# A change to a kernel

A Trainium2 kernel in raw Bass. Each change is traced through the code before it is run; then its result is given, and at the end why.

## The inputs

From the reference program:

~~~python
kernel_name = 'mk_dlrm_tower_d1_rec_r8_dc2d2c'
~~~

The reference program's inputs, by name, type and shape:

~~~text
r_dense: float32 [512, 128]
ids: int32 [512, 26]
tbl_0: float32 [1250, 128]
tbl_1: float32 [125000, 128]
tbl_2: float32 [1250, 128]
tbl_3: float32 [1250, 128]
tbl_4: float32 [1000, 128]
tbl_5: float32 [1250, 128]
tbl_6: float32 [1250, 128]
tbl_7: float32 [1000, 128]
tbl_8: float32 [1000, 128]
tbl_9: float32 [1250, 128]
tbl_10: float32 [1250, 128]
tbl_11: float32 [1000, 128]
tbl_12: float32 [1000, 128]
tbl_13: float32 [12500, 128]
tbl_14: float32 [1250, 128]
tbl_15: float32 [1000, 128]
tbl_16: float32 [1250, 128]
tbl_17: float32 [1250, 128]
tbl_18: float32 [1250, 128]
tbl_19: float32 [12500, 128]
tbl_20: float32 [1000, 128]
tbl_21: float32 [1000, 128]
tbl_22: float32 [1000, 128]
tbl_23: float32 [12500, 128]
tbl_24: float32 [1250, 128]
tbl_25: float32 [1000, 128]
W_top1: float32 [479, 512]
b_top1: float32 [512]
W_top2: float32 [512, 256]
b_top2: float32 [256]
W_top3: float32 [256, 1]
~~~

## The kernel

This version passes the check below. Lines that stand in the diff are not repeated here, as marked.

~~~python
from contextlib import ExitStack
import concourse.bass as bass
from concourse import mybir
VOCABS = [1250, 125000, 1250, 1250, 1000, 1250, 1250, 1000, 1000, 1250, 1250, 1000, 1000, 12500, 1250, 1000,
          1250, 1250, 1250, 12500, 1000, 1000, 1000, 12500, 1250, 1000]
P = 128
B = 512
F = len(VOCABS)
HOT = [4, 7, 8, 11, 12, 15, 20, 21, 22, 25]
GATHERED = [f for f in range(F) if f not in HOT]
NH, NG = len(HOT), len(GATHERED)
V = F + 1
KH = 8
HP = P
KD = 6
RAW = 4
HALF = 64
# ... lines 18 to 53 stand in the diff
    ACT = mybir.ActivationFunctionType
    with ExitStack() as ctx:
        def sb(name, shape, dt=f32):
            return ctx.enter_context(nc.sbuf_tensor(name, shape, dt))
        def ps(name, shape):
            return ctx.enter_context(nc.psum_tensor(name, shape, f32))
        def sem(name):
            return ctx.enter_context(nc.semaphore(name))
        ids_sb = sb("ids_sb", [P, 2, CHUNKS], i32)
        rows = sb("rows", [P, CHUNKS], i32)
        gathered = sb("gathered", [P, CHUNKS, P])
        ident = sb("ident", [P, P])
        pick = sb("pick", [P, NH], f32r)
        hot_sb = sb("hot_sb", [HP, RAW, KH, P])
        hot_high = sb("hot_high", [HP, 2, KH, P], f32r)
        hot_low = sb("hot_low", [HP, 2, KH, P], f32r)
        hot_ids_sb = sb("hot_ids_sb", [NH, B], i32)
        hot_ids_r = sb("hot_ids_r", [P, B], f32r)
# ... lines 72 to 78 stand in the diff
        b1_sb = sb("b1_sb", [P, N1])
        w2_sb = sb("w2_sb", [P, N1, H2])
        b2_sb = sb("b2_sb", [P, N2])
        w3_sb = sb("w3_sb", [P, N2])
        h1_sb = sb("h1_sb", [P, N1, TILE])
        h2_sb = sb("h2_sb", [P, N2, TILE])
        y_sb = sb("y_sb", [1, B])
        found = ps("found", [P, 2, BANK])
        turned = ps("turned", [P, 2, BANK])
        early = ps("early", [P, 2, BANK])
        layers = ps("layers", [P, 2, BANK])
# ... lines 90 to 105 stand in the diff
        ident_zero = sem("ident_zero")
# ... lines 107 to 113 stand in the diff
        ids_spread = sem("ids_spread")
        high_ready = sem("high_ready")
        low_ready = sem("low_ready")
        onehot_dve = sem("onehot_dve")
        distance_ready = sem("distance_ready")
# ... lines 119 to 131 stand in the diff
        late_act = sem("late_act")
        h1_first = sem("h1_first")
        h1_second = sem("h1_second")
# ... lines 135 to 177 stand in the diff
        def _(sp):
            sp.dma_start(ids_sb[:, :, :], ids_and_base).then_inc(ids_in, 16)
            for f in range(NH):
# ... lines 181 to 189 stand in the diff
            sp.dma_start(b2_sb[:, :], b2).then_inc(small_in, 16)
            sp.dma_start(w3_sb[:, :], w3).then_inc(small_in, 16)
            sp.wait_ge(y_out, TILES)
            sp.dma_start(y, y_sb[:, :]).then_inc(stored, 16)
            sp.wait_ge(stored, 16)
        @block.gpsimd
        def _(pool):
            nc.gpsimd.memset(ident[:, :], 0.0).then_inc(ident_zero, 1)
            pool.wait_ge(ident_zero, 1)
            nc.gpsimd.affine_select(out=ident[:, :], in_=ident[:, :], compare_op=ALU.not_equal, fill=1.0,
                                    base=0, pattern=[[-1, P]], channel_multiplier=1).then_inc(ident_ready, 1)
            nc.gpsimd.iota(hot_rows[:, :], [[1, KH]], base=0, channel_multiplier=KH,
                           allow_small_or_imprecise_dtypes=True).then_inc(hot_rows_ready, 1)
            pool.wait_ge(rows_ready, 1)
            for c in range(CHUNKS):
                nc.gpsimd.indirect_dma_start(
                    gathered[:, c, :], None, table,
                    bass.IndirectOffsetOnAxis(rows[:, c:c + 1].bitcast(u32), 0),
                ).then_inc(landed[c], 16)
        @block.tensor
        def _(pe):
# ... lines 211 to 234 stand in the diff
                    pe.wait_ge(vecs_dve, groups - emptied_by_scalar(groups))
            def turn(group):
                if group >= 2:
                    emptied(group - 1)
                for c in range(group * GROUP, (group + 1) * GROUP):
                    pe.wait_ge(landed[c], 16)
# ... lines 241 to 368 stand in the diff
                else:
# ... lines 370 to 377 stand in the diff
            copy = nc.vector.tensor_copy
            def one_hot(f):
                if f:
                    dve.wait_ge(distance_ready, f + 1)
                else:
                    dve.wait_ge(ids_spread, 1)
                if f >= 2:
                    dve.wait_ge(found_ready, f - 1)
                n = KD // 2
                for k in (0, n):
                    nc.vector.tensor_tensor(
                        onehot[:, f % 2, k:k + n, :],
                        early[:, f % 2, :].unsqueeze(1).to_broadcast([HP, n, B]),
                        hot_rows[:, k:k + n].unsqueeze(2).to_broadcast([HP, n, B]), ALU.is_equal,
                    ).then_inc(onehot_dve, 1)
                dve.wait_ge(high_ready, f + 1)
                nc.vector.tensor_tensor(hot_low[:, f % 2, :, :], hot_sb[:, f % RAW, :, :],
                                        hot_high[:, f % 2, :, :].bitcast(f32), ALU.subtract).then_inc(low_ready, 1)
            def vectors(group):
                dve.wait_ge(turned_ready, group + 1)
# ... lines 398 to 448 stand in the diff
                return nc.scalar.activation(dst, src, ACT.Copy)
            def distances(f, bank):
                act.wait_ge(ids_spread, f + 2)
                if f:
                    act.wait_ge(onehot_act, f)
                for k in range(KD, KH):
                    last = nc.scalar.activation(distance[:, k - KD, :], bank, ACT.Abs,
                                                bias=hot_rows[:, k:k + 1], scale=-1.0)
                last.then_inc(distance_ready, 1)
            def one_hot(f):
                if f >= 2:
                    act.wait_ge(found_ready, f - 1)
                act.wait_ge(distance_ready, f + 1)
                nc.scalar.activation(onehot[:, f % 2, KD:KH, :], distance[:, :, :], ACT.Relu,
                                     bias=1.0, scale=-1.0).then_inc(onehot_act, 1)
            def high(f):
                act.wait_ge(hot_in[f], 16)
# ... lines 466 to 491 stand in the diff
            act.dma_start(hot_ids_sb[:, :], hot_ids).then_inc(hot_ids_in, 16)
            act.wait_ge(ident_ready, 1)
            copy(pick[:, :], ident[:, 0:NH])
            act.wait_ge(hot_ids_in, 16)
# ... lines 496 to 545 stand in the diff
    import concourse.bacc as bacc
# ... lines 547 to 566 stand in the diff
        hot_table[:VOCABS[f], i] = x[f"tbl_{f}"]
    arrays = {
        "table": np.concatenate([x[f"tbl_{f}"] for f in GATHERED]),
        "ids_and_base": np.ascontiguousarray(
            np.stack([chunked(x["ids"][:, GATHERED]), chunked(np.tile(first, (B, 1)))], axis=1)),
        "dense_t": np.ascontiguousarray(x["r_dense"].T),
        "hot_table": np.ascontiguousarray(hot_table.reshape(HP, KH, NH, P).transpose(0, 2, 1, 3)),
        "hot_ids": np.ascontiguousarray(x["ids"][:, HOT].T),
        "w1_pairs": w1_pairs,
        "w1_dense": np.ascontiguousarray(w1[n_pairs:]),
        "b1": np.ascontiguousarray(x["b_top1"].reshape(N1, P).T),
        "w2": np.ascontiguousarray(x["W_top2"].reshape(N1, P, H2).transpose(1, 0, 2)),
        "b2": np.ascontiguousarray(x["b_top2"].reshape(N2, P).T),
        "w3": np.ascontiguousarray(x["W_top3"].reshape(N2, P).T),
    }
    nc = bacc.Bacc("TRN2", target_bir_lowering=False, num_devices=1)
    aps = [nc.dram_tensor(name, a.shape, mybir.dt.from_np(a.dtype), kind="ExternalInput").ap()
           for name, a in arrays.items()]
    y = nc.dram_tensor("y", (1, B), mybir.dt.float32, kind="ExternalOutput").ap()
    program(nc, *aps, y)
    r = run_bass_kernel_spmd(nc, [arrays], core_ids=[0])
    return r.results[0]["y"].reshape(B, 1)
~~~

## The check

Each version is built for the chip and then run in the instruction-level simulator with its race detector on. The run must end, and the outputs must be finite and agree with the reference within bounds. A version can fail by a data race, a semaphore race, a deadlock, NaN or inf, wrong values, a read of memory that it has not written, or a refusal by the build. The simulator fills memory that was never written with NaN and refuses most reads of bytes that still belong to an earlier tile. The race detector takes semaphore waits and drains, with what follows from them, as order. Queue order serves between TensorE's matmuls and transposes, except in the row-tile case below; on another engine it does not order a compute instruction's write after an earlier compute instruction's read, whatever the distance. It also counts as data races, when nothing orders them, two engines on one PSUM bank and 32-partition quadrant, reads included; two matmuls from different row tiles of one tiling mode into one bank and quadrant; and two Pool instructions in which different Q7 cores both read or both write the same 16 partitions, the cores being counted from each operand's start partition. A wait on an engine's compute instruction covers its earlier compute instructions. Most reads of SBUF or PSUM bytes last written under another tensor's name are refused, padding included.

## Change 1, to the kernel above

~~~diff
--- before.py
+++ after.py
@@ -18,36 +18,30 @@
 TILE = 2 * HALF
 TILES = B // TILE
 LAST = TILES - 1
-CHUNKS = TILES * NG
+HALVES = B // HALF
+CHUNKS = B * NG // P
 GROUP = 4
 GROUPS = CHUNKS // GROUP
-EARLY_GROUPS = NH - 1
 QUAD = 32
 PER = HALF // 4
-LOW = 3
-SLOTS = (V - LOW) // 4
-COPIES = 2
-ROWS = V + COPIES
-DENSE = COPIES + NH
-FIRST = DENSE + 1
-LATE = 4
+RUN = 4
+TWICE = range(10, 16)
+EXTRA = len(TWICE)
+SIZE = V + EXTRA
+SLOTS = 5
+EARLY = 3
+QUAD_FIRST = (0, 5, 17, 22)
+SMALL = ((2, 11), (3, 14))
+MIDDLE = range(10, 18)
+LATE = [first + slot for first in QUAD_FIRST for slot in range(EARLY, SLOTS)]
+DENSE = 24
+HOT_AT = [v for v in range(V) if v not in MIDDLE and v not in LATE and v != DENSE]
 H1, H2 = 512, 256
 N1, N2 = H1 // P, H2 // P
 BANK = 512
-SCALAR_GROUPS = (0, 1, 2, 3, 4, 5, 6, 7, 10, 12, 14, 15)
+SCALAR_GROUPS = (0, 1, 3, 4, 6, 8, 10, 12, 14)
 def emptied_by_scalar(groups):
     return sum(g in SCALAR_GROUPS for g in range(groups))
-def groups_of(tile, fields):
-    return -(-(tile * NG + fields) // GROUP)
-def segments(group):
-    out = []
-    for i in range(GROUP):
-        tile, field = divmod(group * GROUP + i, NG)
-        if out and out[-1][0] == tile:
-            out[-1][2] += 1
-        else:
-            out.append([tile, field, 1, i * TILE])
-    return out
 def program(nc, table, ids_and_base, dense_t, hot_table, hot_ids, w1_pairs, w1_dense, b1, w2, b2, w3, y):
     f32, f32r, i32, u32 = mybir.dt.float32, mybir.dt.float32r, mybir.dt.int32, mybir.dt.uint32
     ALU = mybir.AluOpType
@@ -72,7 +66,8 @@
         hot_rows = sb("hot_rows", [HP, KH])
         onehot = sb("onehot", [HP, 2, KH, B], f32r)
         distance = sb("distance", [HP, KH - KD, B])
-        vecs = sb("vecs", [P, ROWS, B])
+        dense_sb = sb("dense_sb", [P, B])
+        vecs = sb("vecs", [P, B // RUN, SIZE, RUN])
         pairs = sb("pairs", [P, TILES, SLOTS, TILE])
         w1p_sb = sb("w1p_sb", [P, SLOTS, H1])
         w1d_sb = sb("w1d_sb", [P, H1])
@@ -90,16 +85,37 @@
         def dots(half):
             bank = (early, found)[half % 4 // 2][:, half % 2, :]
             return bank.rearrange("p (g c) -> p g c", c=QUAD)
-        late_dots = early[:, 0, 0:LATE * QUAD].rearrange("p (c g) -> p c g", g=QUAD)
+        late_dots = early[:, 0, 0:len(LATE) * PER].rearrange("p (q c g) -> p q c g", q=4, g=PER)
         h1_ps = [[layers[:, i // 2, i % 2 * TILE:(i % 2 + 1) * TILE] for i in range(N1)] for t in range(LAST)]
         h1_ps.append([early[:, 1, 0:TILE], turned[:, 0, 0:TILE], layers[:, 1, 0:TILE], layers[:, 0, 0:TILE]])
-        h2_ps = [[layers[:, o, 2 * TILE:3 * TILE] for o in range(N2)] for t in range(LAST)]
+        h2_ps = [[layers[:, 1, (2 + o) * TILE:(3 + o) * TILE] for o in range(N2)] for t in range(LAST)]
         h2_ps.append([found[:, o, 0:TILE] for o in range(N2)])
-        y_ps = [layers[0:1, 0, 3 * TILE:4 * TILE] for t in range(LAST)] + [turned[0:1, 1, 0:TILE]]
+        y_ps = [layers[0:1, 0, 2 * TILE:3 * TILE] for t in range(LAST)] + [turned[0:1, 1, 0:TILE]]
+        whole = vecs[:, :, :, :]
+        def vec_ap(sample, position, dims):
+            start = whole.offset + (sample // RUN * SIZE + EXTRA + position) * RUN + sample % RUN
+            return bass.AP(whole.tensor, start, [whole.ap[0]] + dims)
+        def rows_of(sample):
+            return vec_ap(sample, -EXTRA, [[RUN, QUAD]])
+        def all_of(sample):
+            return vec_ap(sample, 0, [[RUN, V]])
+        def late_of(sample):
+            return vec_ap(sample, LATE[0], [[17 * RUN, 2], [5 * RUN, 2], [RUN, 2]])
+        def one_vector(position, first, n):
+            return vecs[:, first // RUN:(first + n) // RUN, EXTRA + position, :]
+        def middle_part(half, position, n):
+            return vec_ap(half * HALF, position, [[SIZE * RUN, HALF // RUN], [RUN, n], [1, RUN]])
+        def late_part(half, a):
+            return vec_ap(half * HALF, LATE[4 * a], [[SIZE * RUN, HALF // RUN], [5 * RUN, 2], [RUN, 2], [1, RUN]])
+        def turned_part(group, first, dims):
+            bank = turned[:, group % 2, first * HALF:BANK]
+            return bass.AP(bank.tensor, bank.offset, [bank.ap[0], [RUN, HALF // RUN]] + dims + [[1, RUN]])
         ids_in = sem("ids_in")
         dense_in = sem("dense_in")
+        dense_out = sem("dense_out")
         hot_in = [sem(f"hot_in{f}") for f in range(NH)]
         hot_ids_in = sem("hot_ids_in")
+        w1d_in = sem("w1d_in")
         w1_in = sem("w1_in")
         w2_in = sem("w2_in")
         small_in = sem("small_in")
@@ -107,7 +123,7 @@
         ident_ready = sem("ident_ready")
         hot_rows_ready = sem("hot_rows_ready")
         hot_ids_zero = sem("hot_ids_zero")
-        pairs_zero = sem("pairs_zero")
+        late_zero = sem("late_zero")
         rows_ready = sem("rows_ready")
         landed = [sem(f"landed{c}") for c in range(CHUNKS)]
         pick_ready = sem("pick_ready")
@@ -119,13 +135,15 @@
         onehot_act = sem("onehot_act")
         found_ready = sem("found_ready")
         found_out = sem("found_out")
+        rest_ready = sem("rest_ready")
+        rest_out = sem("rest_out")
         turned_ready = sem("turned_ready")
         vecs_dve = sem("vecs_dve")
         vecs_act = sem("vecs_act")
         dots_ready = sem("dots_ready")
         late_ready = sem("late_ready")
-        low_dve = sem("low_dve")
-        low_act = sem("low_act")
+        base_dve = sem("base_dve")
+        base_act = sem("base_act")
         pairs_dve = sem("pairs_dve")
         pairs_act = sem("pairs_act")
         late_dve = sem("late_dve")
@@ -135,43 +153,44 @@
         h1_last = sem("h1_last")
         h1_act = sem("h1_act")
         h1_dve = sem("h1_dve")
-        h2_first = sem("h2_first")
-        h2_second = sem("h2_second")
+        h2_ready = sem("h2_ready")
         h2_act = sem("h2_act")
         h2_dve = sem("h2_dve")
         y_sum = sem("y_sum")
         y_out = sem("y_out")
         stored = sem("stored")
         def empty_turned(copy, group):
-            for tile, field, n, col in segments(group):
-                src = turned[:, group % 2, col:col + n * TILE].rearrange("p (f s) -> p f s", s=TILE)
-                last = copy(vecs[:, FIRST + field:FIRST + field + n, tile * TILE:(tile + 1) * TILE], src)
-            return last
-        def lift(engine, copy, half, quads, low_done, done):
+            half = group // 2
+            if group % 2 == 0:
+                copy(middle_part(half, -EXTRA, EXTRA), turned_part(group, 0, [[HALF, EXTRA]]))
+                return copy(middle_part(half, MIDDLE[0], len(MIDDLE)), turned_part(group, 0, [[HALF, len(MIDDLE)]]))
+            copy(late_part(half, 0), turned_part(group, 0, [[2 * HALF, 2], [HALF, 2]]))
+            return copy(late_part(half, 1), turned_part(group, 4, [[2 * HALF, 2], [HALF, 2]]))
+        def lift(engine, copy, half, quads, base_done, done):
             tile = half // 2
             src = dots(half)
-            n_rows, n_slots = (ROWS, SLOTS) if tile < LAST else (ROWS - LATE, SLOTS - 1)
+            n = SLOTS if half < HALVES - 1 else EARLY
             def samples(j):
                 at = half % 2 * HALF + j * PER
                 return slice(at, at + PER)
-            for q in range(4):
+            for q in (2, 3, 0, 1):
                 for j in quads:
-                    at = LOW - 1 + q
-                    cols = src[QUAD * j:QUAD * j + n_rows, :, at:at + 4 * (n_slots - 1) + 1:4]
-                    dst = pairs[QUAD * q:QUAD * q + n_rows, tile, 0:n_slots, samples(j)]
-                    last = copy(dst, cols.rearrange("p g t -> p t g"))
-                if q == 0:
-                    last.then_inc(low_done, 1)
-            engine.wait_ge(low_done, half + 1)
-            for j in quads:
-                cols = src[QUAD * j:QUAD * j + COPIES, :, 0:2]
-                last = copy(pairs[0:COPIES, tile, 0:2, samples(j)], cols.rearrange("p g t -> p t g"))
+                    cols = src[QUAD * j:QUAD * (j + 1), :, QUAD_FIRST[q]:QUAD_FIRST[q] + n]
+                    last = copy(pairs[QUAD * q:QUAD * (q + 1), tile, 0:n, samples(j)], cols.rearrange("p g t -> p t g"))
+                if q == 3:
+                    last.then_inc(base_done, 1)
+            engine.wait_ge(base_done, half + 1)
+            for q, first in SMALL:
+                for j in quads:
+                    cols = src[QUAD * j:QUAD * j + EXTRA, :, first:first + EARLY]
+                    last = copy(pairs[QUAD * q:QUAD * q + EXTRA, tile, 0:EARLY, samples(j)],
+                                cols.rearrange("p g t -> p t g"))
             last.then_inc(done, 1)
         def lift_late(copy, quads):
             for q in range(4):
                 for j in quads:
-                    dst = pairs[QUAD * q:QUAD * q + ROWS, LAST, SLOTS - 1, QUAD * j:QUAD * (j + 1)]
-                    last = copy(dst, late_dots[QUAD * j:QUAD * j + ROWS, q, :])
+                    dst = pairs[QUAD * q:QUAD * (q + 1), LAST, EARLY:SLOTS, HALF + j * PER:HALF + (j + 1) * PER]
+                    last = copy(dst, late_dots[QUAD * j:QUAD * (j + 1), q, :, :])
             return last
         block = ctx.enter_context(nc.Block())
         @block.sync
@@ -181,9 +200,9 @@
                 if f >= RAW:
                     sp.wait_ge(low_ready, f - RAW + 1)
                 sp.dma_start(hot_sb[:, f % RAW, :, :], hot_table[:, f, :, :]).then_inc(hot_in[f], 16)
-                if f == RAW - 1:
-                    sp.dma_start(vecs[:, DENSE, :], dense_t).then_inc(dense_in, 16)
-            sp.dma_start(w1d_sb[:, :], w1_dense).then_inc(w1_in, 16)
+                if f == 0:
+                    sp.dma_start(dense_sb[:, :], dense_t).then_inc(dense_in, 16)
+                    sp.dma_start(w1d_sb[:, :], w1_dense).then_inc(w1d_in, 16)
             sp.dma_start(w1p_sb[:, :, :], w1_pairs).then_inc(w1_in, 16)
             sp.dma_start(b1_sb[:, :], b1).then_inc(small_in, 16)
             sp.dma_start(w2_sb[:, :, :], w2).then_inc(w2_in, 16)
@@ -211,24 +230,28 @@
             def spread_ids(f, bank):
                 chosen = pick[:, f:f + 1].to_broadcast([P, HP])
                 nc.tensor.matmul(bank, chosen, hot_ids_r[:, :], start=True, stop=True).then_inc(ids_spread, 1)
-            def look_up(f):
+            def high_part(f, first, n):
+                for k in range(KH):
+                    if first == 0 and k in (0, KD // 2):
+                        pe.wait_ge(onehot_dve, 2 * f + (1 if k == 0 else 2))
+                    if first == 0 and k == KD:
+                        pe.wait_ge(onehot_act, f + 1)
+                    nc.tensor.matmul(found[:, f % 2, first:first + n], hot_high[:, f % 2, k, :],
+                                     onehot[:, f % 2, k, first:first + n], start=k == 0, stop=False)
+            def low_part(f, first, n):
+                for k in range(KH):
+                    last = nc.tensor.matmul(found[:, f % 2, first:first + n], hot_low[:, f % 2, k, :],
+                                            onehot[:, f % 2, k, first:first + n], start=False, stop=k == KH - 1)
+                return last
+            def look_up(f, n):
                 if f >= 2:
                     pe.wait_ge(found_out, f - 1)
                 pe.wait_ge(high_ready, f + 1)
-                for k in range(KH):
-                    if k in (0, KD // 2):
-                        pe.wait_ge(onehot_dve, 2 * f + (1 if k == 0 else 2))
-                    if k == KD:
-                        pe.wait_ge(onehot_act, f + 1)
-                    nc.tensor.matmul(found[:, f % 2, :], hot_high[:, f % 2, k, :], onehot[:, f % 2, k, :],
-                                     start=k == 0, stop=False)
+                high_part(f, 0, n)
                 if f + 2 < NH:
                     spread_ids(f + 2, early[:, f % 2, :])
                 pe.wait_ge(low_ready, f + 1)
-                for k in range(KH):
-                    last = nc.tensor.matmul(found[:, f % 2, :], hot_low[:, f % 2, k, :], onehot[:, f % 2, k, :],
-                                            start=False, stop=k == KH - 1)
-                last.then_inc(found_ready, 1)
+                low_part(f, 0, n).then_inc(found_ready, 1)
             def emptied(groups):
                 pe.wait_ge(vecs_act, emptied_by_scalar(groups))
                 if groups > emptied_by_scalar(groups):
@@ -241,128 +264,153 @@
                     at = c % GROUP * P
                     last = nc.tensor.transpose(turned[:, group % 2, at:at + P], gathered[:, c, :], ident[:, :])
                 last.then_inc(turned_ready, 1)
-            def dot_products(half):
-                tile = half // 2
-                n = ROWS if tile < LAST else ROWS - LATE
-                emptied(groups_of(tile, NG if tile < LAST else NG - LATE))
-                if half >= 4:
-                    pe.wait_ge(pairs_dve, half - 3)
-                    pe.wait_ge(pairs_act, half - 3)
+            def dot_products(half, first=0, n=PER):
+                if first == 0:
+                    emptied(2 * half + 2 if half < HALVES - 1 else 2 * half + 1)
+                    if half >= 4:
+                        pe.wait_ge(pairs_dve, half - 3)
+                        pe.wait_ge(pairs_act, half - 3)
                 bank = dots(half)
+                for g in range(first, first + n):
+                    for j in range(4):
+                        s = half * HALF + j * PER + g
+                        last = nc.tensor.matmul(bank[QUAD * j:QUAD * (j + 1), g, 0:V], rows_of(s), all_of(s),
+                                                start=True, stop=True)
+                if first + n == PER:
+                    last.then_inc(dots_ready, 1)
+            def late_dot_products():
+                pe.wait_ge(vecs_act, emptied_by_scalar(GROUPS) + 1)
+                pe.wait_ge(vecs_dve, GROUPS - emptied_by_scalar(GROUPS))
                 for g in range(PER):
                     for j in range(4):
-                        s = half * HALF + j * PER + g
-                        last = nc.tensor.matmul(bank[QUAD * j:QUAD * j + n, g, 0:n - COPIES - 1], vecs[:, 0:n, s],
-                                                vecs[:, COPIES + 1:n, s], start=True, stop=True)
-                last.then_inc(dots_ready, 1)
-            def late_dot_products():
-                emptied(GROUPS)
-                for g in range(QUAD):
-                    for j in range(4):
-                        s = LAST * TILE + j * QUAD + g
-                        last = nc.tensor.matmul(late_dots[QUAD * j:QUAD * j + ROWS, :, g], vecs[:, 0:ROWS, s],
-                                                vecs[:, ROWS - LATE:ROWS, s], start=True, stop=True)
+                        s = (HALVES - 1) * HALF + j * PER + g
+                        out = late_dots[QUAD * j:QUAD * (j + 1), :, :, g].rearrange("p q c -> p (q c)")
+                        last = nc.tensor.matmul(out, rows_of(s), late_of(s), start=True, stop=True)
                 last.then_inc(late_ready, 1)
-            def dense_part(t, i):
-                nc.tensor.matmul(h1_ps[t][i], w1d_sb[:, i * P:(i + 1) * P],
-                                 vecs[:, DENSE, t * TILE:(t + 1) * TILE], start=True, stop=False)
+            def dense_part(t, i, start=True):
+                nc.tensor.matmul(h1_ps[t][i], w1d_sb[:, i * P:(i + 1) * P], dense_sb[:, t * TILE:(t + 1) * TILE],
+                                 start=start, stop=False, skip_group_check=True)
             def pairs_part(t, i, slots):
                 for s in slots:
                     last = nc.tensor.matmul(h1_ps[t][i], w1p_sb[:, s, i * P:(i + 1) * P], pairs[:, t, s, :],
-                                            start=False, stop=s == SLOTS - 1)
+                                            start=False, stop=s == SLOTS - 1, skip_group_check=True)
                 return last
             def lifted(halves):
                 pe.wait_ge(pairs_dve, halves)
                 pe.wait_ge(pairs_act, halves)
-            def first_layer(t):
+            def first_layer(t, i):
+                if i == 0:
+                    if t:
+                        pe.wait_ge(h1_act, t)
+                    if t >= 2:
+                        pe.wait_ge(y_out, t - 1)
+                if i == 2 and t:
+                    pe.wait_ge(h2_dve, t)
                 if t:
-                    pe.wait_ge(h2_act, t)
-                    pe.wait_ge(h2_dve, t)
-                else:
-                    pe.wait_ge(w1_in, 32)
-                if t >= 2:
-                    pe.wait_ge(y_out, t - 1)
-                dense_part(t, 0)
-                dense_part(t, 2)
-                lifted(2 * t + 2)
-                pairs_part(t, 0, range(SLOTS))
-                dense_part(t, 1)
-                pairs_part(t, 1, range(SLOTS)).then_inc(h1_first, 1)
-                pairs_part(t, 2, range(SLOTS))
-                dense_part(t, 3)
-                pairs_part(t, 3, range(SLOTS)).then_inc(h1_second, 1)
+                    dense_part(t, i)
+                if i == 0:
+                    lifted(2 * t + 2)
+                last = pairs_part(t, i, range(SLOTS))
+                if i == 1:
+                    last.then_inc(h1_first, 1)
+                if i == 3:
+                    last.then_inc(h1_second, 1)
             def second_part(t, o, i):
                 return nc.tensor.matmul(h2_ps[t][o], w2_sb[:, i, o * P:(o + 1) * P], h1_sb[:, i, :],
                                         start=i == 0, stop=i == N1 - 1)
             def second_layer(t):
                 pe.wait_ge(h1_act, t + 1)
                 pe.wait_ge(h1_dve, t + 1)
-                for i in range(N1):
-                    last = second_part(t, 1, i)
-                last.then_inc(h2_second, 1)
-                if t:
-                    pe.wait_ge(y_out, t)
-                for i in range(N1):
-                    last = second_part(t, 0, i)
-                last.then_inc(h2_first, 1)
+                for o in range(N2):
+                    for i in range(N1):
+                        last = second_part(t, o, i)
+                last.then_inc(h2_ready, 1)
             def third_layer(t):
-                pe.wait_ge(h2_act, t + 1)
+                if t < LAST:
+                    pe.wait_ge(h1_act, min(t + 2, LAST))
+                else:
+                    pe.wait_ge(h2_act, 1)
+                if t < LAST:
+                    pe.wait_ge(h2_dve, t + 1)
                 nc.tensor.matmul(y_ps[t], w3_sb[:, 0:1], h2_sb[:, 0, :], start=True, stop=False)
-                pe.wait_ge(h2_dve, t + 1)
+                if t == LAST:
+                    pe.wait_ge(h2_dve, t + 1)
                 nc.tensor.matmul(y_ps[t], w3_sb[:, 1:2], h2_sb[:, 1, :], start=False, stop=True).then_inc(y_sum, 1)
             pe.wait_ge(pick_ready, 1)
             spread_ids(0, early[:, 0, :])
-            spread_ids(0, layers[:, 0, :])
+            spread_ids(0, found[:, 1, :])
             spread_ids(1, early[:, 1, :])
-            for f in range(NH):
-                look_up(f)
-                if f >= 1:
-                    turn(f - 1)
             pe.wait_ge(dense_in, 16)
+            pe.wait_ge(w1d_in, 16)
+            dense_part(0, 0)
+            dense_part(0, 1, start=False)
+            dense_part(0, 2)
+            dense_part(0, 3, start=False)
+            for f in range(NH - 1):
+                look_up(f, B)
+                if f >= 2:
+                    turn(f - 2)
+            look_up(NH - 1, B // 2)
+            turn(7)
+            pe.wait_ge(dense_out, 1)
             pe.wait_ge(found_out, NH)
             dot_products(0)
+            high_part(NH - 1, B // 2, B // 2)
             dot_products(1)
+            low_part(NH - 1, B // 2, B // 2).then_inc(rest_ready, 1)
             dot_products(2)
-            dot_products(3)
+            turn(8)
+            pe.wait_ge(w1_in, 16)
+            first_layer(0, 0)
+            pe.wait_ge(rest_out, 1)
+            dot_products(3, 0, PER // 2)
+            first_layer(0, 1)
+            dot_products(3, PER // 2, PER // 2)
+            first_layer(0, 2)
             turn(9)
-            first_layer(0)
-            turn(10)
+            first_layer(0, 3)
+            dot_products(4)
             pe.wait_ge(w2_in, 16)
             second_layer(0)
+            first_layer(1, 0)
+            turn(10)
+            first_layer(1, 1)
+            first_layer(1, 2)
             turn(11)
-            first_layer(1)
+            first_layer(1, 3)
             pe.wait_ge(small_in, 48)
-            pe.wait_ge(h1_act, 2)
             third_layer(0)
-            dot_products(4)
             dot_products(5)
             second_layer(1)
             turn(12)
-            first_layer(2)
+            first_layer(2, 0)
+            first_layer(2, 1)
             turn(13)
-            turn(14)
-            pe.wait_ge(h1_act, 3)
+            first_layer(2, 2)
+            first_layer(2, 3)
             third_layer(1)
             dot_products(6)
+            second_layer(2)
+            turn(14)
+            dense_part(LAST, 0)
             dot_products(7)
-            second_layer(2)
+            dense_part(LAST, 1)
+            pe.wait_ge(h2_dve, LAST)
+            dense_part(LAST, 2)
+            third_layer(2)
             turn(15)
-            dense_part(LAST, 0)
-            dense_part(LAST, 1)
             lifted(2 * TILES)
-            pairs_part(LAST, 0, range(SLOTS - 1))
-            pairs_part(LAST, 1, range(SLOTS - 1))
-            third_layer(2)
+            pairs_part(LAST, 0, range(EARLY))
+            pairs_part(LAST, 1, range(EARLY))
             late_dot_products()
-            dense_part(LAST, 2)
-            pairs_part(LAST, 2, range(SLOTS - 1))
+            pairs_part(LAST, 2, range(EARLY))
             pe.wait_ge(y_out, LAST)
             dense_part(LAST, 3)
-            pairs_part(LAST, 3, range(SLOTS - 1))
+            pairs_part(LAST, 3, range(EARLY))
             pe.wait_ge(late_dve, 1)
             pe.wait_ge(late_act, 1)
             for i in range(N1):
-                pairs_part(LAST, i, (SLOTS - 1,)).then_inc(h1_last, 1)
+                pairs_part(LAST, i, range(EARLY, SLOTS)).then_inc(h1_last, 1)
             for i in range(N1):
                 if i % 2 == 0:
                     pe.wait_ge(h1_act, LAST + 1 + i // 2)
@@ -370,8 +418,7 @@
                     pe.wait_ge(h1_dve, LAST + 1 + i // 2)
                 first = second_part(LAST, 0, i)
                 second = second_part(LAST, 1, i)
-            first.then_inc(h2_first, 1)
-            second.then_inc(h2_second, 1)
+            second.then_inc(h2_ready, 1)
             third_layer(LAST)
         @block.vector
         def _(dve):
@@ -398,51 +445,62 @@
                 empty_turned(copy, group).then_inc(vecs_dve, 1)
             def products(half):
                 dve.wait_ge(dots_ready, half + 1)
-                lift(dve, copy, half, (0, 1), low_dve, pairs_dve)
+                lift(dve, copy, half, (0, 1), base_dve, pairs_dve)
             def rectify(t, i):
                 return nc.vector.tensor_scalar(h1_sb[:, i, :], h1_ps[t][i], b1_sb[:, i:i + 1], 0.0, ALU.add, ALU.max)
             def hidden(t):
                 dve.wait_ge(h1_second, t + 1)
                 rectify(t, 2)
                 rectify(t, 3).then_inc(h1_dve, 1)
-            def second_hidden(t):
-                dve.wait_ge(h2_second, t + 1)
-                nc.vector.tensor_scalar(h2_sb[:, 1, :], h2_ps[t][1], b2_sb[:, 1:2], 0.0,
-                                        ALU.add, ALU.max).then_inc(h2_dve, 1)
+            def second_hidden(t, outputs):
+                dve.wait_ge(h2_ready, t + 1)
+                for o in outputs:
+                    last = nc.vector.tensor_scalar(h2_sb[:, o, :], h2_ps[t][o], b2_sb[:, o:o + 1], 0.0,
+                                                   ALU.add, ALU.max)
+                last.then_inc(h2_dve, 1)
             nc.vector.memset(hot_ids_r[:, :].bitcast(f32), 0.0).then_inc(hot_ids_zero, 1)
-            nc.vector.memset(pairs[:, 0:2, :, :], 0.0).then_inc(pairs_zero, 1)
+            for a in range(2):
+                nc.vector.memset(late_part(HALVES - 1, a), 0.0).then_inc(late_zero, 1)
             dve.wait_ge(ids_in, 16)
             nc.vector.tensor_tensor(rows[:, :], ids_sb[:, 0, :], ids_sb[:, 1, :], ALU.add).then_inc(rows_ready, 1)
             dve.wait_ge(hot_rows_ready, 1)
             for f in range(NH):
                 one_hot(f)
-            nc.vector.memset(pairs[:, 2:4, :, :], 0.0).then_inc(pairs_zero, 1)
-            vectors(8)
-            dve.wait_ge(pairs_zero, 2)
+                if f in (6, 9):
+                    vectors(f - 4)
+            dve.wait_ge(dense_in, 16)
+            copy(one_vector(DENSE, 0, B), dense_sb[:, :].rearrange("p (n r) -> p n r", r=RUN)).then_inc(dense_out, 1)
+            vectors(7)
             products(0)
             products(1)
+            dve.wait_ge(rest_ready, 1)
+            copy(one_vector(HOT_AT[NH - 1], B // 2, B // 2),
+                 found[:, (NH - 1) % 2, B // 2:B].rearrange("p (n r) -> p n r", r=RUN)).then_inc(rest_out, 1)
             products(2)
             products(3)
             vectors(9)
             dve.wait_ge(small_in, 48)
             hidden(0)
-            second_hidden(0)
+            products(4)
+            second_hidden(0, range(N2))
             vectors(11)
             hidden(1)
-            products(4)
             products(5)
-            second_hidden(1)
+            second_hidden(1, range(N2))
+            vectors(13)
             hidden(2)
-            vectors(13)
             products(6)
-            second_hidden(2)
+            second_hidden(2, range(N2))
             products(7)
+            dve.wait_ge(turned_ready, GROUPS)
+            dve.wait_ge(dots_ready, HALVES)
+            copy(late_part(HALVES - 1, 1), turned_part(GROUPS - 1, 4, [[2 * HALF, 2], [HALF, 2]])).then_inc(vecs_dve, 1)
             dve.wait_ge(late_ready, 1)
             lift_late(copy, (0, 1)).then_inc(late_dve, 1)
             for i in (1, 3):
                 dve.wait_ge(h1_last, i + 1)
                 rectify(LAST, i).then_inc(h1_dve, 1)
-            second_hidden(LAST)
+            second_hidden(LAST, (1,))
         @block.scalar
         def _(act):
             def copy(dst, src):
@@ -466,26 +524,22 @@
                 if f >= 2:
                     act.wait_ge(found_ready, f - 1)
                 copy(hot_high[:, f % 2, :, :], hot_sb[:, f % RAW, :, :]).then_inc(high_ready, 1)
-            def keep_found(f):
+            def keep_found(f, n):
                 act.wait_ge(found_ready, f + 1)
-                if f < COPIES:
-                    copy(vecs[:, f, :], found[:, f % 2, :])
-                copy(vecs[:, COPIES + f, :], found[:, f % 2, :]).then_inc(found_out, 1)
+                copy(one_vector(HOT_AT[f], 0, n),
+                     found[:, f % 2, 0:n].rearrange("p (n r) -> p n r", r=RUN)).then_inc(found_out, 1)
             def vectors(group):
                 act.wait_ge(turned_ready, group + 1)
                 empty_turned(copy, group).then_inc(vecs_act, 1)
             def products(half):
                 act.wait_ge(dots_ready, half + 1)
-                lift(act, copy, half, (2, 3), low_act, pairs_act)
+                lift(act, copy, half, (2, 3), base_act, pairs_act)
             def rectify(t, i):
                 return nc.scalar.activation(h1_sb[:, i, :], h1_ps[t][i], ACT.Relu, bias=b1_sb[:, i:i + 1])
             def hidden(t):
                 act.wait_ge(h1_first, t + 1)
                 rectify(t, 0)
                 rectify(t, 1).then_inc(h1_act, 1)
-            def second_hidden(t):
-                act.wait_ge(h2_first, t + 1)
-                nc.scalar.activation(h2_sb[:, 0, :], h2_ps[t][0], ACT.Relu, bias=b2_sb[:, 0:1]).then_inc(h2_act, 1)
             def result(t):
                 act.wait_ge(y_sum, t + 1)
                 copy(y_sb[0:1, t * TILE:(t + 1) * TILE], y_ps[t]).then_inc(y_out, 1)
@@ -496,50 +550,50 @@
             act.wait_ge(hot_ids_zero, 1)
             copy(hot_ids_r[0:NH, :], hot_ids_sb[:, :]).then_inc(pick_ready, 1)
             act.wait_ge(hot_rows_ready, 1)
-            distances(0, layers[:, 0, :])
+            distances(0, found[:, 1, :])
+            high(0)
             one_hot(0)
-            high(0)
             distances(1, early[:, 1, :])
             for f in range(NH):
                 if f + 1 < NH:
                     high(f + 1)
                     one_hot(f + 1)
                 if f >= 1:
-                    keep_found(f - 1)
-                if f >= 2:
-                    vectors(f - 2)
+                    keep_found(f - 1, B)
+                if f >= 3 and f - 3 in SCALAR_GROUPS:
+                    vectors(f - 3)
                 if f + 2 < NH:
                     distances(f + 2, early[:, f % 2, :])
-            keep_found(NH - 1)
-            act.wait_ge(pairs_zero, 2)
+            keep_found(NH - 1, B // 2)
             products(0)
             products(1)
+            vectors(8)
             products(2)
             products(3)
             act.wait_ge(small_in, 48)
             hidden(0)
+            products(4)
             vectors(10)
-            second_hidden(0)
             hidden(1)
             result(0)
-            products(4)
             products(5)
-            second_hidden(1)
             vectors(12)
             hidden(2)
-            vectors(14)
             result(1)
             products(6)
-            second_hidden(2)
+            vectors(14)
             products(7)
-            vectors(15)
+            act.wait_ge(turned_ready, GROUPS)
+            act.wait_ge(dots_ready, HALVES)
+            copy(late_part(HALVES - 1, 0), turned_part(GROUPS - 1, 0, [[2 * HALF, 2], [HALF, 2]])).then_inc(vecs_act, 1)
             result(2)
             act.wait_ge(late_ready, 1)
             lift_late(copy, (2, 3)).then_inc(late_act, 1)
             for i in (0, 2):
                 act.wait_ge(h1_last, i + 1)
                 rectify(LAST, i).then_inc(h1_act, 1)
-            second_hidden(LAST)
+            act.wait_ge(h2_ready, LAST + 1)
+            nc.scalar.activation(h2_sb[:, 0, :], h2_ps[LAST][0], ACT.Relu, bias=b2_sb[:, 0:1]).then_inc(h2_act, 1)
             result(LAST)
 def kernel(**inputs):
     import numpy as np
@@ -547,20 +601,28 @@
     from concourse.bass_utils import run_bass_kernel_spmd
     x = {name: np.asarray(a) for name, a in inputs.items()}
     def chunked(a):
-        return a.reshape(TILES, TILE, NG).transpose(0, 2, 1).reshape(CHUNKS, P).T
+        by_half = a.reshape(HALVES, HALF, NG).transpose(0, 2, 1)
+        return by_half.reshape(CHUNKS, P).T
     first = np.cumsum([0] + [VOCABS[f] for f in GATHERED[:-1]]).astype(np.int32)
     w1 = x["W_top1"]
-    ref_number = [f + 1 for f in HOT] + [0] + [f + 1 for f in GATHERED]
+    ref_number = [0] * V
+    for fields, positions in ((HOT, HOT_AT), (GATHERED, list(MIDDLE) + LATE)):
+        for f, v in zip(fields, positions):
+            ref_number[v] = f + 1
     pair_row = {pair: r for r, pair in enumerate(zip(*np.triu_indices(V, k=1)))}
+    row_vector = list(TWICE) + list(range(QUAD - EXTRA))
     w1_pairs = np.zeros((P, SLOTS, H1), w1.dtype)
-    for m in range(1, V):
-        for n in range(m):
-            if m < LOW:
-                at = (n, m - 1)
-            else:
-                slot, quad = divmod(m - LOW, 4)
-                at = (QUAD * quad + COPIES + n, slot)
-            w1_pairs[at] = w1[pair_row[tuple(sorted((ref_number[n], ref_number[m])))]]
+    placed = set()
+    for slot in range(SLOTS):
+        for quad, first_column in enumerate(QUAD_FIRST):
+            small = dict(SMALL).get(quad) if slot < EARLY else None
+            for row, n in enumerate(row_vector):
+                m = first_column + slot if small is None or row >= EXTRA else small + slot
+                pair = tuple(sorted((ref_number[n], ref_number[m])))
+                if n != m and pair not in placed:
+                    placed.add(pair)
+                    w1_pairs[QUAD * quad + row, slot] = w1[pair_row[pair]]
+    assert len(placed) == V * F // 2
     n_pairs = V * F // 2
     hot_table = np.zeros((HP * KH, NH, P), w1.dtype)
     for i, f in enumerate(HOT):
~~~

### Trace

1. The diff, in order.
- Constants: HALVES=8, CHUNKS=512*16/128=64, GROUPS=16, RUN=4, SIZE=27+6=33, SLOTS=5, EARLY=3, QUAD_FIRST, SMALL, MIDDLE, LATE, DENSE=24, HOT_AT, SCALAR_GROUPS.
- Buffers: dense_sb; vecs becomes [P,128,33,4]; pairs has 5 slots.
- PSUM views: late_dots, h2_ps, y_ps, and hand-built APs.
- Semaphores: dense_out, w1d_in, late_zero, rest_ready/rest_out, base_*, h2_ready.
- empty_turned, lift and lift_late are rewritten; the sync, tensor, vector and scalar schedules and the host packing change.

2. Positions. LATE = [3,4,8,9,20,21,25,26]. MIDDLE is 10..17, DENSE is 24. HOT_AT = 0,1,2,5,6,7,18,19,22,23: ten, equal to NH. MIDDLE plus LATE is 16, equal to NG. late_of starts at 3 with steps 17, 5, 1: 3,4,8,9,20,21,25,26, which matches. rows_of has 32 positions: six copies of 10..15, then 0..25; row_vector agrees.

3. Space. vecs is 128*33*4*4=67584 B (before 29*512*4=59392 B), dense_sb adds 2048, gathered stays 32768. pairs goes from 4*6*128*4=12288 to 4*5*128*4=10240, and w1p_sb from 12288 to 10240. In bytes: ids_sb 512, rows 256, gathered 32768, ident 512, pick 40, hot_sb 4*8*128*4=16384, hot_high 8192, hot_low 8192, hot_ids_sb 2048, hot_ids_r 2048, hot_rows 32, onehot 2*8*512*4=32768, distance 4096, dense_sb 2048, vecs 67584, pairs 10240, w1p 10240, w1d 2048, b1 16, w2 4096, b2 8, w3 8, h1 2048, h2 1024, y 2048. The sum is 209256 B. The limit is about 208 KiB; about 3,600 B remain. Rounding each of the few small tensors up to 32 B adds less than 100 B, so it fits.

4. Gather layout. Chunk c covers two fields of one half; a half has 8 chunks, hence groups 2h and 2h+1. Group 2h holds fields 0..7 as 64-column blocks, stored at MIDDLE; TWICE takes the first six. Group 2h+1 holds LATE fields. late_part(a) covers LATE[4a], with steps 5 and 1: 3,4,8,9, then 20,21,25,26. turned_part strides 2*HALF and HALF match. AP rank: partition plus [4,16],[64,2]... turned_part for late is partition, [4,16],[128,2],[64,2],[1,4]: five dims, four of them free.

5. Is that rank legal? The Trainium skill describes the ISA operand as start address and a 4-D tensor layout of step/num pairs, with the partitions carried apart. Four free dims therefore likely fit; and late_part has the same rank. For a memset of late_part the same holds. middle_part has three free dims. Order of dims agrees on both sides: 16 × 2 × 2 × 4. All steps stay within the row: 132*16 of 16896.

6. tensor_copy dtype: fp32 source in PSUM to fp32 SBUF. Matmul operands rows_of and all_of step 4 elements along the free dim; partition dim is whole.ap[0]. rows_of(sample) is 32 columns, output partitions QUAD*j..+32, so column tile j. all_of has 27 columns, output g,0:27 of a 32-column slot. PER=16, so 16*32=512 fills a bank. Each matmul has start=True in its own quadrant; this clears bits, and no accumulation there is open. In dots banks, early/found only.

7. Initialised reads. all_of(s) for halves 0..6 needs positions 0..26: hot by keep_found, middle, late by groups, dense by copy. For half 7, group 15 is not landed at dot_products(7); late positions are zeroed by two memsets. Does anything order those memsets before PE reads and before the last copies? PE waits vecs_dve counts later on DVE, and a wait on an engine's compute instruction covers its earlier compute instructions. The ACT copy of late_part(7,0) waits dots_ready 8, which follows PE's wait on DVE work. Closed through dots_ready. The DVE copy likewise waits dots_ready.

8. Hot vectors: keep_found(f) increments found_out. keep_found(9, 256) writes the first 256 samples, halves 0..3. dots(3) reads samples 192..255. The rest copy (samples 256..511) is awaited by rest_out before dot_products(3). All eight copied halves are covered.

9. Bank use in look_up(9): found[:,1,:]. dot_products(0) → early 0, (1) → early 1, (2) → found 0, (3) → found 1. high_part(9,256,256) in found 1 uses start=True at k=0 after keep_found(9) read columns 0:256; found_out NH was awaited before. The bits cleared belong to finished sums. Onehot waits are skipped for first≠0, but those counts were already met. low_part(9, rest) is on the same bank; between them dot_products(1) targets early 1. DVE's rest copy reads found 1 after rest_ready; dot_products(3) waits rest_out. No engine conflict there: ACT's keep_found(9) is done before high_part. hot_high[:,1] and onehot[:,1] are not rewritten after f=9.

10. early banks before dots(0): early 0 last held spread ids f=8, early 1 f=9; DVE one_hot(9) and ACT distances(9) read them. PE waited onehot_dve 20 and onehot_act 10 in look_up(9). onehot_act follows distance_ready. Closed.

11. Startup: spread_ids(0, found[:,1,:]) as the ACT copy of distance. look_up(1) writes found 1 with start; needs ACT distances(0) read done. look_up(0) waits onehot_act 1, which follows ACT's distances(0). Spread order: ids_spread 1 = early 0, 2 = found 1, 3 = early 1. distances(f) waits f+2: 2, 3. DVE one_hot(0) waits ids_spread 1, and one_hot(1) waits distance_ready 2, after ids_spread 3. The two readers of early 1 are kept apart. ACT now runs high(0) before one_hot(0); high(0) waits hot_in[0] only. Fine.

12. h1_ps for tile 0: layers bank 0 holds i=0,1, bank 1 holds i=2,3. dense_part(0,0) start=True clears the whole bank's bits; dense_part(0,1,start=False) overwrites on clear bits. Does the written region of i=1 have clear bits? Clearing covers the full bank, so yes. dense_part(0,2) and (0,3) likewise. pairs_part then accumulates with start=False, no other start in layers before it: first_layer(0,·) skips dense_part for t=0. Good. second_layer(0) writes layers 1 columns 256..511 with start=True after first_layer(0,3). h1 i=2,3 are then finished; it waits h1_dve 1.

13. Tile 1: first_layer(1,0) waits h1_act 1, dense_part start=True in layers 0, pairs complete; (1,1) start=True clears bits of (1,0), finished. Bank 0 holds y at columns 256..383. ACT reads of layers 0: hidden(0) done by h1_act 1. third_layer(0) writes y in layers 0 after first_layer(1,1) posts h1_first; ACT hidden(1) reads layers 0, and third_layer(0) waits h1_act min(2,3)=2. first_layer(1,2) waits h2_dve 1: DVE's reading of layers 1 over. third_layer(0) also waits h2_dve 1.

14. result(0) reads layers 0 after y_sum 1. PE next touches layers 0 at first_layer(2,0): h1_act 2, y_out 1. Good. third_layer(1) waits h1_act min(3,3)=3, h2_dve 2. h1 for LAST is elsewhere: dense_part(3,0) → early 1, (3,1) → turned 0, (3,2) → layers 1, (3,3) → layers 0. third_layer(2): h1_act 3, h2_dve 3; result(2) reads layers 0; dense_part(3,3) waits y_out 3. dense_part(3,2) waits h2_dve 3. Good.

15. dense_part(3,0) → early 1 between turn(14) and dot_products(7). dots(5) used early 1 (half 5: 5%4//2=0, bank 1). Lifts of half 5 must be read: no wait at dense_part itself. dot_products(6) waited pairs_dve/act 3 only. Other cover: second_layer(2) waits h1_act 3 and h1_dve 3; on DVE hidden(2) is after products(5), on ACT after products(5) too. Closed.

16. dense_part(3,1) → turned 0 columns 0:128 after dot_products(7), which waits emptied(15), i.e. group 14 emptied. turned 0's last user is group 14. Closed. turn(15) writes turned 1 (emptied(14)). y_ps[3] is turned 1: third_layer(3) comes after late_dot_products, which waits both group-15 copies. Those two copies, however, read turned bank 1 on DVE and on ACT at once.

17. Are they ordered? ACT: waits turned_ready 16 and dots_ready 8, then copies turned_part(15,0,…), which is turned[:,1,…] on all partitions. DVE: waits turned_ready 16, dots_ready 8, then copies turned_part(15,4,…), also turned[:,1,…]. Columns 0:256 and 256:512 of one 2 KiB bank, all four quadrants. ACT then posts vecs_act, DVE vecs_dve; neither engine waits on the other's count. ACT's prior waits are dots_ready and turned_ready from PE; DVE's are the same. No edge exists between them in either direction.

18. The Trainium skill states that ScalarE-read with VectorE-read on one bank × quadrant raises the collision, disjoint columns included. Could an earlier wait separate them? ACT products(7) and DVE products(7) both end with base and pairs counts that only PE waits on; base_act is waited by ACT, base_dve by DVE. PE's lifted(8) precedes late_dot_products and gates neither copy. Nothing closes it.

19. Other shared-bank reads: lift keeps DVE on quadrants 0,1 and ACT on 2,3, including lift_late, so those are separated. SMALL rewrites rows 0..5 of quadrants 2 and 3 after base_done: a same-engine write order with wait; each engine writes its own sample columns.

20. late_zero is never awaited by an unseen count in print, but the memsets precede DVE work PE waits on. emptied_by_scalar(16)=9, and vecs_act waits 10: ACT posts for 9 listed groups plus one, which is reachable. vecs_dve waits 7: groups 2,5,7,9,11,13 and the last copy make 7. dots_ready reaches 8 without group 15, so no cycle appears here.

21. Ranking: the unordered pair of reads of turned bank 1, all partitions, by VectorE and ScalarE for group 15 holds on every schedule, since the detector asks for ordering rather than timing. No earlier certain fault was found. The forecast is a data race by PSUM bank conflict.

Verdict before the run: it fails with a data race (chance of passing: 6 in 100).

### Result

The version failed with a data race.

~~~text
PsumBankConflict: PSUM bank conflict (core 0): DVE READ(turned) and the earlier Activation READ(turned) both use PSUM bank 3, partitions 0-31, and nothing orders them: the earlier instruction is Activation instruction #176 and engine DVE is only synchronized with Activation instructions through #163.
Prior Instruction I-1978 : ACT Activation wait:S[dots_ready]>=8 out=[dt.float32@vecs_set+14820:[[16896, 128], [132, 16], [20, 2], [1, 8]]] in=[dt.float32@turned_set+512:[[1024, 128], [4, 16], [64, 4], [1, 4]], 0, 1, 0] func=ActivationFunctionType.Copy  update:S[vecs_act]++1
Current Instruction I-1683 : DVE TensorCopy wait:S[dots_ready]>=8 out=[dt.float32@vecs_set+14888:[[16896, 128], [132, 16], [20, 2], [1, 8]]] in=[dt.float32@turned_set+768:[[1024, 128], [4, 16], [64, 4], [1, 4]]]  update:S[vecs_dve]++1
~~~

## Trying a fix

Steps 17 and 18: for group 15, DVE I-1683 and Activation I-1978 both read `turned` bank 3 unordered. A `vecs_act` wait must separate them. Separately, `dot_products(7)` sees zeroed LATE rows, yet ascending `slot` places pairs such as (0, 3) there; late slots must claim pairs first.

~~~diff
--- before.py
+++ after.py
@@ -495,4 +495,5 @@
             dve.wait_ge(turned_ready, GROUPS)
             dve.wait_ge(dots_ready, HALVES)
+            dve.wait_ge(vecs_act, emptied_by_scalar(GROUPS) + 1)
             copy(late_part(HALVES - 1, 1), turned_part(GROUPS - 1, 4, [[2 * HALF, 2], [HALF, 2]])).then_inc(vecs_dve, 1)
             dve.wait_ge(late_ready, 1)
@@ -614,5 +615,5 @@
     w1_pairs = np.zeros((P, SLOTS, H1), w1.dtype)
     placed = set()
-    for slot in range(SLOTS):
+    for slot in reversed(range(SLOTS)):
         for quad, first_column in enumerate(QUAD_FIRST):
             small = dict(SMALL).get(quad) if slot < EARLY else None
~~~

Count 10 of `vecs_act` follows the scalar copy of group 15, which waits only on PE counts already due, so no cycle forms. Reversing `slot` moves every pair with a LATE vector to slots 3 and 4, written by `lift_late` for half 7; the set of placed pairs, and so the assert, stays the same. Space is unchanged. The remaining risk is a fault in the final tile that the stop at this race hid. Chance of passing: 85 in 100.

The patched version passed the check.

The run confirms that the kernel with both edits passes; it was not run on a chip. Since no run tried either edit alone, the wrong values behind the `slot` edit rest on the code. The wait cures the race and gives up the overlap of the two group-15 copies. "A `vecs_act` wait must separate them" and "late slots must claim pairs first" are too strong: ACT could wait for `vecs_dve` 7, and early slots could skip LATE rows.

## Why change 1 failed

The checker's rule decides: two engines on one PSUM bank and quadrant need an order, reads included. In the earlier kernel each group had a single reader; `vectors(15)` was ACT's alone.

The second fault follows from the code. A weight row must meet a product computed after both its vectors arrived. For half 7 the late pass recomputes only the LATE columns. In ascending `slot` order, 7 LATE rows (vector 26 is never a row) took their pairs with the 12 early columns: 84 pairs weighted where the product is zero. Before the change `for n in range(m)` kept the row below the column and the late fields stood last, so no early column needed a late row.

A chip would be harmed when the reads overlap, which the shared gates make likely (not run): the Trainium skill's PSUM page reports PSUM_COLLISION and mostly wrong data for ScalarE and VectorE reads, disjoint columns included.

The trace in hindsight. The forecast was right, and steps 16 and 17 decided it. One clause of step 18 is wrong, though the same sentence corrects it: the base counts are waited on by their own engines, not by PE. The conclusion stands. The result does not test the four free dims of steps 4 and 5: the message prints each operand with three, since `[128, 2]` and `[64, 2]` of `turned_part` appear merged, as do `[4, 2]` and `[1, 4]` of `late_part`. The pass of the patched version bears out the later schedule as far as the check reaches. The trace named no second fault: step 7 asked whether the zeroed rows were initialised and ordered, and not whether a weight relied on their products.

To carry over. When the emptying of one PSUM tile is split between ScalarE and VectorE, check whether the two halves lie in one bank and the same quadrants; disjoint columns and a shared wait on the producer give the two readers no order. Where zeros stand in for data that lands later, check that no weight relies on a product taken from them.
